# A change to a kernel

A Trainium2 kernel in raw Bass. Each change is traced through the code before it is run; then its result is given, and at the end why.

## The inputs

From the reference program:

~~~python
kernel_name = 'mk_vit_tower_postln_d2_tok_img1024_r4_194d34'
~~~

The reference program's inputs, by name, type and shape:

~~~text
x: float32 [8, 256, 64, 2]
L0_tok_log_dt: float32 [256]
L0_tok_inv_A_real: float32 [256, 64]
L0_tok_A_imag: float32 [256, 64]
L0_tok_B_ri: float32 [256, 64, 2]
L0_attn_Wqkv: float32 [256, 768]
L0_attn_Wout: float32 [256, 256]
L0_attn_head_scales: float32 [8]
L0_attn_head_dirs: float32 [8, 3]
L0_ffn_ln_g: float32 [256]
L0_ffn_ln_b: float32 [256]
L0_ffn_wq: float32 [256, 256]
L0_ffn_wk: float32 [256, 256]
L0_ffn_wv: float32 [256, 256]
L0_ffn_wo: float32 [256, 256]
L0_ffn_gate_w: float32 [8, 256]
L0_ffn_w1: float32 [8, 256, 1024]
L0_ffn_b1: float32 [8, 1024]
L0_ffn_w2: float32 [8, 1024, 256]
L0_ffn_b2: float32 [8, 256]
L1_attn_Wq: float32 [256, 128]
L1_attn_Wk: float32 [256, 128]
L1_attn_Wv: float32 [256, 256]
L1_attn_Wgk1: float32 [256, 16]
L1_attn_Wgk2: float32 [16, 128]
L1_attn_bgk2: float32 [128]
L1_attn_Wg: float32 [256, 256]
L1_attn_Wo: float32 [256, 256]
L1_attn_gw: float32 [64]
L1_ffn_W1: float32 [8, 256, 1024]
L1_ffn_b1: float32 [8, 1024]
L1_ffn_W2: float32 [8, 1024, 256]
L1_ffn_b2: float32 [8, 256]
L1_ffn_Wg: float32 [256, 8]
L1_ffn_bg: float32 [8]
~~~

## The kernel

This version passes the check below. Parts that the changes do not touch are left out, as marked.

~~~python
import numpy as np
from contextlib import ExitStack
import concourse.bass as bass
from concourse import mybir
fp32 = mybir.dt.float32
f32r = mybir.dt.float32r
bf16 = mybir.dt.bfloat16
i32 = mybir.dt.int32
u32 = mybir.dt.uint32
ALU = mybir.AluOpType
ACT = mybir.ActivationFunctionType
AX = mybir.AxisListType
P = 128
B, T, D = 8, 256, 256
N_STATE = 64
# ... lines 16 to 18 left out
class Counted:
    def __init__(self, eng, sem):
        self.eng, self.sem, self.n = eng, sem, 0
    def mark(self, ins):
        self.n += 1
        ins.then_inc(self.sem, 1)
        return ins
    def step(self, ins):
        self.mark(ins)
        self.eng.wait_ge(self.sem, self.n)
    def sync(self):
        if self.n:
            self.eng.wait_ge(self.sem, self.n)
class Weights:
    def __init__(self, nc, ctx, whole, io):
        def sb(name, shape):
            return ctx.enter_context(nc.sbuf_tensor(name, shape, fp32))
        def rows_view(ap):
            return ap.rearrange("(c p) n -> p c n", p=P)
        self.loaded = whole.enter_context(nc.semaphore("weights_loaded"))
# ... lines 39 to 50 left out
        def w_in(dst, src):
            self.loads.append((dst, src))
# ... lines 53 to 57 left out
        for dst, n in ((self.wq1, "wq"), (self.wk1, "wk"), (self.wv1, "wv"), (self.wo1, "wo")):
            w_in(dst[:, :, :], rows_view(io[f"L0_ffn_{n}"]))
# ... lines 60 to 71 left out
class Constants:
    PARTS = {"q_hi": (0, 2), "q_lo": (1, 3), "k_hi": (0, 3), "k_lo": (1, 2)}
    N_POOL, N_ONES = 12, 5
    def __init__(self, nc, ctx, whole):
        def sb(name, shape, dt=fp32):
            return ctx.enter_context(nc.sbuf_tensor(name, shape, dt))
        self.in_place, self.ready = whole.enter_context(nc.semaphore("c_in_place")), whole.enter_context(nc.semaphore("c_ready"))
# ... lines 79 to 90 left out
    def by_pool(self, pool, g, ident):
        done = self.in_place
        g.memset(self.onesr[:, :], 1.0).then_inc(done, 1)
        g.tensor_copy(self.identb[:, :], ident[:, :]).then_inc(done, 1)
# ... lines 95 to 105 left out
                        base=0, pattern=[[1, P]], channel_multiplier=-1).then_inc(done, 1)
        g.affine_select(out=self.mask_g[:, :], in_=self.mask_g[:, :], compare_op=ALU.is_ge, fill=0.0,
                        base=0, pattern=[[1, P]], channel_multiplier=-1).then_inc(done, 1)
        g.memset(self.v0[:, :, :, 32:33], 1.0).then_inc(self.ones_col, 1)
        for buf in range(2):
            for kt in range(2):
                g.memset(self.vpad[:, buf, kt, :, 8:9], 1.0).then_inc(self.ones_col, 1)
        pool.wait_ge(self.ones_col, self.N_ONES)
    def by_vector(self, dve, v, ident, wt):
        s = Counted(dve, self.steps)
        gp, gq, row_of, head_rows = self.gp, self.gq, self.row_of, self.head_rows
        dve.wait_ge(wt.loaded, 16 * len(wt.loads))
        wq = wt.wqkv0[:, :, 0:D].rearrange("p c (h k) -> p c h k", h=8)
        for c in range(DC):
            s.step(v.tensor_tensor(gp[:, c], wq[:, c, :, 0:3], wt.dirs[:, :, :], ALU.mult))
            s.step(v.tensor_reduce(gq[:, c, :], gp[:, c], AX.X, ALU.add))
            s.step(v.tensor_tensor(gq[:, c, :], gq[:, c, :], wt.hsc[:, :], ALU.mult))
            s.step(v.tensor_tensor(gp[:, c], wt.dirs[:, :, :],
                                   gq[:, c, :].unsqueeze(2).to_broadcast([P, 8, 3]), ALU.mult))
            s.step(v.tensor_scalar(wt.wqkv0[:, c, 0:D], wt.wqkv0[:, c, 0:D], 32 ** -0.5, None, ALU.mult))
            s.step(v.tensor_tensor(wq[:, c, :, 0:3], wq[:, c, :, 0:3], gp[:, c], ALU.add))
        s.step(v.tensor_scalar(wt.wq1[:, :, :], wt.wq1[:, :, :], 8 ** -0.5, None, ALU.mult))
        s.mark(v.tensor_reduce(row_of[:, :], ident[:, :].rearrange("p (j r) -> p r j", j=4), AX.X, ALU.add))
        for k in self.spread:
            s.mark(v.memset(self.spread[k][:, :].bitcast(fp32), 0.0))
        s.sync()
        s.mark(v.tensor_tensor(head_rows[:, :], row_of[:, 0:4:2], row_of[:, 1:4:2], ALU.add))
        for k, parts in self.PARTS.items():
            for part in parts:
                s.mark(v.tensor_copy(self.spread[k][:, :].rearrange("p (h q d) -> p h q d", h=4, q=4)[:, :, part, :],
                                     row_of[:, :].rearrange("p (h d) -> p h d", h=4)))
        s.sync()
        dve.wait_ge(self.in_place, 1)
        for i in range(2):
            s.mark(v.tensor_scalar(self.pick[:, i, :], self.onesr[:, 0:P], head_rows[:, i:i + 1], None, ALU.mult))
        s.sync()
        dve.sem_inc(self.ready, 1)
def s4_tokens(nc, ctx, whole, x, log_dt, inv_a_real, a_imag, b_ri, h0, ident, xs, weights, consts):
    CH, HF, NB, NA = B, T // P, 64, 4
    HP, GT = P, 32
    GROUPS = ((0, 32), (32, 32), (64, 32), (96, 16), (112, 16))
    NG = len(GROUPS)
    M = CH * NA
    J = P // M
    TI = GT // J
    def tokens_of(g):
# ... lines 152 to 158 stand in the diff
    exi = sb("s4_exi", [P, 2 + HF * N_STATE], i32)
# ... lines 160 to 168 stand in the diff
    dk = [sb(f"s4_dk{i}", [P, 2, HP]) for i in range(8)]
    dk2 = sb("s4_sq", [P, HP])
# ... lines 171 to 177 stand in the diff
    ps_out = ps[3:5]
    def factor(k):
        return ps[k // 2][:, k % 2 * 2 * HP:(k % 2 + 1) * 2 * HP].rearrange("p (i t) -> p i t", i=2)
# ... lines 181 to 219 stand in the diff
        shp = [P, tokens, n]
        dr, di = (d[:, i, :].unsqueeze(2).to_broadcast(shp) for i in range(2))
        u = [t1[:, i, 0:tokens * n].rearrange("p (t n) -> p t n", n=n) for i in range(2)]
        w = second[:, 0:tokens * n].rearrange("p (t n) -> p t n", n=n)
        s.mark(v.tensor_tensor(u[0], src[0], dr, ALU.mult))
        s.mark(v.tensor_tensor(u[1], src[0], di, ALU.mult))
        s.step(v.tensor_tensor(w, src[1], di, ALU.mult))
        s.step(v.tensor_tensor(dst[0], u[0], w, ALU.subtract))
        s.step(v.tensor_tensor(w, src[1], dr, ALU.mult))
        s.step(v.tensor_tensor(dst[1], u[1], w, ALU.add))
    with nc.Block() as block:
        @block.sync
        def _(sp):
            sp.dma_start(ea[:, 0:HF], log_dt).then_inc(loaded, 16)
            sp.dma_start(ea[:, HF:].rearrange("p (f n) -> p f n", f=HF),
                         inv_a_real.rearrange("(f p) n -> p f n", p=P)).then_inc(loaded, 16)
# ... lines 236 to 242 stand in the diff
            for n in range(HF * NG - 1):
                g, f = n // HF, n % HF
                sp.wait_ge(copied, n + 1)
                for j in range(J):
                    ti = GROUPS[g][1] // J
                    t0 = f * P + GROUPS[g][0] + j * ti
                    sp.dma_start(h0[t0:t0 + ti].rearrange("t c (a b) -> (c a) t b", b=NB),
                                 out[n % 4][j * M:(j + 1) * M, 0:ti, :]).then_inc(stored[n % 4], 16)
            for k in range(4):
                sp.wait_ge(stored[k], 16 * J * len(range(k, NG * HF, 4)))
        @block.gpsimd
        def _(pool):
            nc.gpsimd.memset(ident[:, :], 0.0).then_inc(constants, 1)
            pool.wait_ge(constants, 1)
            nc.gpsimd.affine_select(out=ident[:, :], in_=ident[:, :], compare_op=ALU.not_equal, fill=1.0,
# ... lines 258 to 288 stand in the diff
        @block.vector
        def _(dve):
            s = Counted(dve, steps)
            v = nc.vector
            dve.wait_ge(loaded, 16 * NLOAD)
            y, r, kf = ex
            s.step(v.tensor_scalar(y[:, :], ea[:, :], -87.0, 88.0, ALU.max, ALU.min))
            s.step(v.tensor_scalar(exi[:, :], y[:, :], 1.4426950408889634, None, ALU.mult))
            s.step(v.tensor_copy(kf[:, :], exi[:, :]))
            s.step(v.scalar_tensor_tensor(r[:, :], kf[:, :], -0.693359375, y[:, :], ALU.mult, ALU.add))
            s.step(v.scalar_tensor_tensor(r[:, :], kf[:, :], 2.12194440e-4, r[:, :], ALU.mult, ALU.add))
            s.step(v.tensor_scalar(y[:, :], r[:, :], 1 / 5040, None, ALU.mult))
            for c in (1 / 720, 1 / 120, 1 / 24, 1 / 6, 1 / 2, 1.0):
                s.step(v.scalar_tensor_tensor(y[:, :], y[:, :], c, r[:, :], ALU.add, ALU.mult))
            s.step(v.tensor_scalar(exi[:, :], kf[:, :], 127.0, float(1 << 23), ALU.add, ALU.mult))
            s.step(v.scalar_tensor_tensor(ea[:, :], y[:, :], 1.0, exi[:, :].bitcast(fp32), ALU.add, ALU.mult))
            a, b, m, dn, w = q
            for f in range(HF):
                s.mark(v.tensor_scalar(a[:, f, :], ea[:, HF + f * N_STATE:HF + (f + 1) * N_STATE],
                                       ea[:, f:f + 1], -0.5, ALU.mult, ALU.mult))
                s.mark(v.tensor_scalar(b[:, f, :], aim[:, f, :], ea[:, f:f + 1], 0.5, ALU.mult, ALU.mult))
            s.sync()
            s.mark(v.tensor_tensor(m[:, :, :], b[:, :, :], b[:, :, :], ALU.mult))
            s.step(v.tensor_scalar(dn[:, :, :], a[:, :, :], -1.0, 1.0, ALU.mult, ALU.add))
            s.mark(v.tensor_tensor(dn[:, :, :], dn[:, :, :], dn[:, :, :], ALU.mult))
            s.step(v.tensor_tensor(w[:, :, :], a[:, :, :], a[:, :, :], ALU.mult))
            s.mark(v.tensor_tensor(dn[:, :, :], dn[:, :, :], m[:, :, :], ALU.add))
            s.step(v.tensor_tensor(w[:, :, :], w[:, :, :], m[:, :, :], ALU.add))
            s.mark(v.reciprocal(dn[:, :, :], dn[:, :, :]))
            s.step(v.tensor_scalar(w[:, :, :], w[:, :, :], -1.0, 1.0, ALU.mult, ALU.add))
            s.mark(v.tensor_tensor(da[:, 0, :, :], w[:, :, :], dn[:, :, :], ALU.mult))
            s.mark(v.scalar_tensor_tensor(da[:, 1, :, :], b[:, :, :], 2.0, dn[:, :, :], ALU.mult, ALU.mult))
            s.sync()
            dve.sem_inc(discrete, 1)
            s.mark(v.memset(p8[:, 0, :, 0:1], 1.0))
            s.mark(v.memset(p8[:, 1, :, 0:1], 0.0))
            dve.wait_ge(da_turned, 1)
            s.step(v.tensor_copy(dk[0][:, :, :], ps[4][:, 0:2 * P].rearrange("p (i t) -> p i t", i=2)))
            dve.sem_inc(squares, 1)
            for k in range(7):
                cur, nxt = dk[k], dk[k + 1]
                s.mark(v.tensor_tensor(dk2[:, :], cur[:, 1, :], cur[:, 1, :], ALU.mult))
                s.step(v.tensor_tensor(nxt[:, 0, :], cur[:, 0, :], cur[:, 0, :], ALU.mult))
                s.mark(v.tensor_tensor(nxt[:, 0, :], nxt[:, 0, :], dk2[:, :], ALU.subtract))
                s.step(v.scalar_tensor_tensor(nxt[:, 1, :], cur[:, 0, :], 2.0, cur[:, 1, :], ALU.mult, ALU.mult))
                dve.sem_inc(squares, 1)
            for k in range(3):
                n = 1 << k
                dve.wait_ge(factors, 2 * (k // 2) + 2)
                powers_of(v, s, [p8[:, i, :, n:2 * n] for i in range(2)], [p8[:, i, :, 0:n] for i in range(2)], factor(k),
                          HP, n)
            dve.sem_inc(eighths, 1)
            dve.wait_ge(factors, 6)
            for g in range(NG):
                pg, tok, count = pw[g % 2][:, :, 0:GROUPS[g][1]], tokens_of(g), GROUPS[g][1]
                if g >= 2:
                    dve.wait_ge(banks_full, g - 1)
                for k in range(3, 6):
                    n = 1 << k
                    if k == 4:
                        dve.wait_ge(heads_in, g + 1)
                    base = [p8[:, i, tok, :] if k == 3 else pg[:, i, :, 0:n] for i in range(2)]
                    powers_of(v, s, [pg[:, i, :, n:2 * n] for i in range(2)], base, factor(k)[:, :, tok], count, n)
                dve.sem_inc(powers, 1)
            dve.wait_ge(constants, 2)
            consts.by_vector(dve, v, ident, weights)
# ... lines 355 to 373 stand in the diff
                nc.scalar.copy(pw[g % 2][:, :, 0:GROUPS[g][1], 0:N8], p8[:, :, tokens_of(g), :]).then_inc(heads_in, 1)
            def negate(g):
                act.wait_ge(strides, g + 1)
# ... lines 377 to 385 stand in the diff
            negate(0)
            for g in range(NG):
                if g + 1 < NG:
# ... lines 389 to 395 stand in the diff
                    if n >= 4:
                        act.wait_ge(stored[n % 4], 16 * J * (n // 4))
                    ti = GROUPS[g][1] // J
                    nc.scalar.copy(out[n % 4][:, 0:ti, :],
                                   ps_out[f][:, 0:ti * NB].rearrange("p (t b) -> p t b", b=NB))\
                        .then_inc(copied, 1)
            n = HF * NG - 1
            act.wait_ge(copied, n + 1)
            for j in range(J):
                ti = GROUPS[-1][1] // J
                t0 = P + GROUPS[-1][0] + j * ti
                act.dma_start(h0[t0:t0 + ti].rearrange("t c (a b) -> (c a) t b", b=NB),
                              out[n % 4][j * M:(j + 1) * M, 0:ti, :]).then_inc(stored[n % 4], 16)
# ... lines 409 to 429 stand in the diff
                if g:
                    pe.wait_ge(copied, HF * g)
                ti = GROUPS[g][1] // J
                for i in range(ti):
                    for part in range(2):
                        for j in range(J):
                            t = j * ti + i
                            for f in range(HF):
                                rows = slice(64 * f, 64 * f + 64)
                                lhs = csn[g % 2][rows, t] if part else cs[g % 2][rows, 0, t]
                                last = nc.tensor.matmul(
                                    ps_out[f][j * M:(j + 1) * M, i * NB:(i + 1) * NB],
                                    lhs.rearrange("p c a -> p (c a)"), pw[g % 2][rows, part, t, :],
                                    start=part == 0, stop=part == 1)
                last.then_inc(banks_full, 1)
class Signals:
    def __init__(self, nc, ctx, prefix):
        self.nc, self.ctx, self.prefix, self.all = nc, ctx, prefix, {}
    def __call__(self, name):
        if name not in self.all:
            self.all[name] = self.ctx.enter_context(self.nc.semaphore(f"{self.prefix}_{name}"))
        return self.all[name]
    def runs(self):
        numbers = sorted(x.num for x in self.all.values())
        starts = [n for n in numbers if n - 1 not in numbers]
        ends = [n + 1 for n in numbers if n + 1 not in numbers]
        return [range(a, b) for a, b in zip(starts, ends)]
def rsqrt_steps(s, v, x, y, a):
    s.step(v.tensor_scalar(y.bitcast(i32), x.bitcast(i32), 1, None, ALU.logical_shift_right))
    s.step(v.tensor_scalar(y.bitcast(i32), y.bitcast(i32), -1.0, float(0x5F3759DF), ALU.mult, ALU.add))
    for _ in range(3):
        s.step(v.scalar_tensor_tensor(a, y, -0.5, y, ALU.mult, ALU.mult))
        s.step(v.tensor_tensor(a, a, x, ALU.mult))
        s.step(v.scalar_tensor_tensor(y, a, 1.5, y, ALU.add, ALU.mult))
PAIRS = B // 2
NTB = 4
TOK = NTB * P
F0 = 1024
FT0 = F0 // P
E_IT = 2
NHG, DK, DV = 4, 32, 64
ST_LAG = 5
AV_LAG = ST_LAG + 1
MT_LAG = 1
PT_RING = 6
# ... lines 475 to 492 left out
class Plan:
# ... lines 494 to 555 left out
    def needs(self, work):
        needs = {side: [[] for _ in slots] for side, slots in work.items()}
# ... lines 558 to 576 left out
    def schedule(self, work, needs):
        tail = {side: [0.0] * len(slots) for side, slots in work.items()}
        moved = True
        while moved:
            moved = False
            for side, slots in work.items():
                for k in reversed(range(len(slots))):
                    pe, dve, act, linked, _ = slots[k]
# ... lines 585 to 597 left out
        while any(at[side] < len(work[side]) for side in work):
            ready = []
            for side in work:
# ... lines 601 to 604 left out
                count = len(takes.split())
                held = self.tickets[len(self.tickets) - 2:] if count == 2 else self.tickets[-2:-1] if count else []
                if any(at[s] <= n and s != side for s, n, _, _ in held):
# ... lines 608 to 610 left out
            _, side = min((t, side) for begin, t, side in ready if begin <= soon)
            begin = next(b for b, _, s in ready if s == side)
# ... lines 613 to 641 left out
class BankUses:
    def __init__(self, tickets):
        self.at, self.freed, self.fills = {}, [], []
        act, dve, fills = ({"a": 0, "b": 0} for _ in range(3))
        for side, _, name, p in tickets:
# ... lines 647 to 669 left out
def main_loop(nc, ctx, whole, io, h0, x3, ident, weights, consts):
    plan = Plan()
    uses = BankUses(plan.tickets)
    def sb(name, shape, dt=fp32, c=ctx):
        return c.enter_context(nc.sbuf_tensor(name, shape, dt))
# ... lines 675 to 685 left out
    rs = {s: [sb(f"rs{i}_{s}", [P, 16]) for i in range(3)] for s in "ab"}
# ... lines 687 to 701 left out
    dr = sb("dr", [P, 2])
# ... lines 703 to 714 left out
    ps = [scores_ps[:, 0, :], scores_ps[:, 1, :], turned_ps[:, 0, :], turned_ps[:, 1, :]] + \
        [ctx.enter_context(nc.psum_tensor(f"ps{i}", [P, 512], fp32)) for i in range(4, 8)]
# ... lines 717 to 727 left out
    def acted(eng, name, p):
        side, n, _ = uses.done(name, p)
        eng.wait_ge(sg("y_act_" + side), n)
    def added(eng, name, p):
        side, _, n = uses.done(name, p)
# ... lines 733 to 738 left out
    def _(sp):
        def load_ha(i):
            p = HA_USES[i][1]
            for bb in range(2):
                sp.dma_start(ha[:, 2 * bb:2 * bb + 2, :],
                             h0[:, p + PAIRS * bb, :].rearrange("(k p) d -> p k d", p=P)).then_inc(sg("ha_in"), 16)
        def load_w(p, i):
            if 4 * p + i >= 2:
                q, k = divmod(4 * p + i - 2, 4)
                filled(sp, (f"up{k // 2}3", f"down{k // 2}1")[k % 2], q)
            dst, sem, _ = w_slot(p, i)
            name = ("L0_ffn_w1", "L0_ffn_w2")[i % 2]
            sp.dma_start(dst.rearrange("p (c n) -> p c n", n=(F0, D)[i % 2]),
                         rows_view(io[name][E_IT * p + i // 2])).then_inc(sem, 16)
        def load_b2(p):
            for e in range(E_IT):
                sp.dma_start(b2b[:, e, :], io["L0_ffn_b2"][E_IT * p + e].partition_broadcast(P))\
                    .then_inc(sg("b2_in"), 16)
        def pause(n):
            for _ in range(n):
                yield
        def x_stream():
            for s in range(len(plan.slots)):
                if s == plan.start["X0", 1] + 7 + AV_LAG:
                    sp.wait_ge(sg("av_done"), plan.base["X0", 1] + 16)
# ... lines 764 to 766 left out
        def next_ha(stage, p, last):
            i = HA_USES.index((stage, p)) + 1
            if i < len(HA_USES):
                filled(sp, last, p)
# ... lines 771 to 779 left out
        def b_stream():
            for p in range(PAIRS):
# ... lines 782 to 787 left out
                if more:
                    sp.wait_ge(sg("b2_used"), p + 1)
# ... lines 790 to 798 left out
                sp.wait_ge(sg("h3"), p + 1)
                for bb in range(2):
                    sp.dma_start(x3[p + PAIRS * bb].rearrange("(k p) d -> p k d", p=P),
# ... lines 802 to 804 left out
        sp.dma_start(b1r[:, :], io["L0_ffn_b1"].rearrange("e (c p) -> (e c) p", p=P)).then_inc(sg("b1_in"), 16)
        load_b2(0)
        plan.weave(x_stream(), a_stream(), b_stream())
        sp.wait_ge(sg("x3_out"), 32 * PAIRS)
    @block.gpsimd
    def _(pool):
# ... lines 811 to 830 left out
    def _(pe):
# ... lines 832 to 883 left out
        def add_maxima(v):
# ... lines 885 to 889 left out
            else:
                mm(bank[:, :].rearrange("p (k n) -> p k n", k=2), which, rows.unsqueeze(1).to_broadcast([32, 2, T]),
                   start=False, stop=True, skip_group_check=True).then_inc(sg("st_full"), 1)
        def mask_blocks(bank, mask, signal):
            mm(bank[:, :].rearrange("p (b k) -> p b k", b=2)[:, :, 0:P], identb[:, :],
               mask[:, :].unsqueeze(1).to_broadcast([P, 2, P]), start=False, stop=True,
               skip_group_check=True).then_inc(sg(signal), 1)
        norms_asked, rows_asked = [0], [0]
        def maxima_t(group):
# ... lines 899 to 903 left out
            for qb in range(2):
                last = tr(ps[5][:, T + qb * P:T + (qb + 1) * P], mx_hl[:, group % 2, qb, :].bitcast(fp32), ident[:, :])
# ... lines 906 to 928 left out
        def outputs_t(u):
# ... lines 930 to 934 left out
            for qb in range(2):
                last = tr(ps[5][:, qb * P:(qb + 1) * P], acc[u.step % 2][:, qb * P:(qb + 1) * P], ident[:, :])
# ... lines 937 to 971 left out
        def transposes(src, name, p):
            for c in range(DC):
                bank = take(f"{name}{c}", p)
                for tb in range(NTB):
                    last = tr(bank[:, tb * P:(tb + 1) * P], src[:, tb, c * P:(c + 1) * P], ident[:, :])
# ... lines 977 to 982 left out
        def tokens(name, p, w, n, side):
# ... lines 984 to 989 left out
        def project(p, name, src, w, side):
            transposes(src, name + "_t", p)
# ... lines 992 to 994 left out
            for n in range(2):
                tokens(f"{name}_{n}", p, w, n, side)
                yield
        def y3(p):
# ... lines 999 to 1006 left out
            for n in range(2):
                tokens(f"v{n}", p, wt.wqkv0[:, :, 2 * D:], n, "a")
                yield
        def y2(p):
            pe.wait_ge(sg("norm"), plan.norms["X0", p])
            yield from project(p, "p0", heads_out["X0"], wt.wout0, "a")
            for _ in range(3):
# ... lines 1014 to 1019 left out
            for n, (t, w) in enumerate(((0, wt.wq1), (0, wt.wk1), (1, wt.wq1), (1, wt.wk1))):
                features(f"n{n}", p, w[:, :, t * P:(t + 1) * P], "a")
                yield
            for n in range(2):
                tokens(f"w{n}", p, wt.wv1, n, "a")
# ... lines 1025 to 1043 left out
        def y1a(p):
# ... lines 1045 to 1051 left out
            for e in range(E_IT):
                mv_ = [tt["b"][:, c, :].rearrange("p (b k t) -> p k b t", b=2, k=2)[:, e] for c in range(DC)]
                w1, sem, count = w_slot(p, 2 * e)
                w1 = w1.rearrange("p (c n) -> p c n", c=DC)
                pe.wait_ge(sem, count)
# ... lines 1057 to 1064 left out
                w2, sem, count = w_slot(p, 2 * e + 1)
                w2 = w2.rearrange("p (c n) -> p c n", c=FT0)
                pe.wait_ge(sem, count)
# ... lines 1068 to 1078 left out
        def y1b(p):
            for _ in range(2):
# ... lines 1081 to 1104 left out
            for bb in range(2):
                last = tr(bank[:, bb * P:(bb + 1) * P], ks[:, 2 * bb * P:(2 * bb + 1) * P], ident[:, :])
# ... lines 1107 to 1139 left out
            for _ in range(3):
# ... lines 1141 to 1143 left out
            for _ in range(2):
# ... lines 1145 to 1155 left out
        tr(ps[0][:, 0:8 * FT0], b1r[:, :], ident[0:8 * FT0, 0:8 * FT0]).then_inc(sg("b1_full"), 1)
        plan.weave(x_stream(), a_stream(), b_stream())
    @block.scalar
    def _(act):
        sc = nc.scalar
        def x_stream():
            for s in range(len(plan.slots)):
                u = plan.last(s, MT_LAG)
                if u and u.ends_group:
# ... lines 1165 to 1167 left out
                    sc.copy(mrow[:, u.group % 2, :], ps[5][:, T:]).then_inc(sg("mrow"), 1)
                u = plan.last(s, AV_LAG + 1)
                if u and u.ends_quad:
# ... lines 1171 to 1173 left out
                    sc.copy(acc[u.step % 2][:, :], ps[4][:, 0:T]).then_inc(sg("acc"), 1)
# ... lines 1175 to 1188 left out
        def turned(name, p, side):
            sc.copy(tt[side][:, 0, :], full(name + "_t0", p)[:, :]).then_inc(sg("y_act_" + side), 1)
        def pause(n):
            for _ in range(n):
                yield
        def y3(p):
# ... lines 1195 to 1198 left out
            for t in range(2):
                sc.copy(qk0[p][:, 0, t, :], full(f"q{t}", p)[:, :]).then_inc(sg("y_act_a"), 1)
# ... lines 1201 to 1203 left out
            for n in range(2):
                sc.copy(v0[p][:, 2 * n:2 * n + 2, :, 0:32],
                        full(f"v{n}", p)[:, :].rearrange("p (b h d) -> p b h d", b=2, h=8)).then_inc(sg("y_act_a"), 1)
                yield
        def y2(p):
# ... lines 1209 to 1213 left out
            for n in range(4):
                sc.copy(nat[("q_hi", "k_hi")[n % 2]][:, n // 2, :], full(f"n{n}", p)[:, :]).then_inc(sg("y_act_a"), 1)
                yield
            for n in range(2):
# ... lines 1218 to 1221 left out
                sc.copy(v1[:, third, :, :], full(f"w{n}", p)[:, :].rearrange("p (b d) -> p b d", b=2))\
# ... lines 1223 to 1225 left out
        def spreading(p, bb):
            if half_free(p, bb):
                act.wait_ge(sg("st_full"), half_free(p, bb))
            for j in (0, 2):
                for which, dst in (("q", q1), ("k", k1)):
                    sc.copy(dst[:, bb, j::4, :],
# ... lines 1232 to 1254 left out
        def y1b(p):
# ... lines 1256 to 1258 left out
            sc.copy(u1[:, :], full("u", p)[0:16, :]).then_inc(sg("y_act_b"), 1)
            yield from pause(2)
            for tb in range(NTB):
                bank = full(f"vg{tb}", p)
                sc.copy(vg[:, tb, :], bank[:, 0:D]).then_inc(sg("y_act_b"), 1)
                sc.copy(ob[:, tb, :], bank[:, D:]).then_inc(sg("y_act_b"), 1)
# ... lines 1265 to 1269 left out
                if tb == 3:
# ... lines 1271 to 1273 left out
                    sc.activation(dr[:, :], dr[:, :], ACT.Exp).then_inc(sg("g_decay"), 1)
# ... lines 1275 to 1283 left out
            sc.copy(kT[:, :, :], full("kt", p)[:, 0:2 * P].rearrange("p (b k) -> p b k", b=2)).then_inc(sg("y_act_b"), 1)
            yield from pause(4)
            for bb in range(2):
                bank = full(f"o{bb}", p)
                sc.activation(tt["b"][:, bb, :], bank[:, :], ACT.Square).then_inc(sg("y_act_b"), 1)
                sc.copy(yb["b"][:, 2 * bb:2 * bb + 2, :], bank[:, :].rearrange("p (b d) -> p b d", b=2))\
# ... lines 1290 to 1305 left out
        sc.copy(b1c[:, :], ps[0][:, 0:8 * FT0]).then_inc(sg("b1_in_place"), 1)
        plan.weave(x_stream(), a_stream(), b_stream())
    @block.vector
    def _(dve):
        v = nc.vector
        def x_stream():
# ... lines 1312 to 1319 left out
            def split(u):
# ... lines 1321 to 1331 left out
                for b in range(2):
                    rows = mx_hl[:, i, b, :].rearrange("p (g r) -> p r g", g=4)
                    raw = mx[:, i, b, :].rearrange("p (e g) -> p e g", e=2)
                    v.tensor_tensor(rows[:, 1:5:2], raw, rows[:, 0:4:2].bitcast(fp32), ALU.subtract)\
                        .then_inc(sg("mx_split"), 1)
            def normalise(u):
# ... lines 1338 to 1344 left out
                v.tensor_tensor(heads_out[u.kind][:, 2 * u.bb:2 * u.bb + 2, h * u.dim:(h + q) * u.dim]
                                .rearrange("p b (h d) -> p b h d", h=q), o[:, :, :, 0:u.dim],
                                rc[:, 0:2 * q].rearrange("p (b h) -> p b h", b=2).unsqueeze(3)
                                .to_broadcast([P, 2, q, u.dim]), ALU.mult).then_inc(sg("norm"), 1)
# ... lines 1349 to 1362 left out
        def pause(n):
            for _ in range(n):
# ... lines 1365 to 1367 left out
        def normalised(side, dst, root):
            for tb in range(NTB):
                s.mark(v.tensor_scalar(dst[:, tb, :], yb[side][:, tb, :], mv[side][:, tb, 0:1], root[:, tb:tb + 1],
                                       ALU.subtract, ALU.mult))
# ... lines 1372 to 1383 left out
        def add_projection(name, p, n, resid, normed, side):
            v.tensor_tensor(yb[side][:, 2 * n:2 * n + 2, :],
                            full(f"{name}_{n}", p)[:, :].rearrange("p (b d) -> p b d", b=2),
                            resid[:, 2 * n:2 * n + 2, :], ALU.add).then_inc(sg("y_dve_" + side), 1)
            added(dve, f"{name}_{n}", p)
# ... lines 1389 to 1403 left out
        def y2(p):
# ... lines 1405 to 1428 left out
            for n in range(4):
                w, bank = "qk"[n % 2], full(f"n{n}", p)
                acted(dve, f"n{n}", p)
                v.tensor_tensor(nat[w + "_lo"][:, n // 2, :], bank[:, :], nat[w + "_hi"][:, n // 2, :].bitcast(fp32),
                                ALU.subtract).then_inc(sg("y_dve_a"), 1)
# ... lines 1434 to 1436 left out
        def spreading(p, bb):
            if half_free(p, bb):
                dve.wait_ge(sg("st_full"), half_free(p, bb))
            for j in (1, 3):
                for which, dst in (("q", q1), ("k", k1)):
                    v.tensor_copy(dst[:, bb, j::4, :],
# ... lines 1443 to 1475 left out
        def y1b(p):
# ... lines 1477 to 1494 left out
            s.step(v.tensor_tensor(gm, gm, ge, ALU.subtract))
# ... lines 1496 to 1502 left out
            for tb in range(NTB):
                s.mark(v.tensor_scalar(gz[:, tb * P:(tb + 1) * P], gG[:, tb * P:(tb + 1) * P], mid[tb], None,
                                       ALU.subtract))
            for bb in range(2):
                s.mark(v.tensor_tensor(dr[:, bb:bb + 1], mid[2 * bb + 1], mid[2 * bb], ALU.subtract))
# ... lines 1508 to 1519 left out
            for h2 in range(NHG // 2):
                for h_ in (2 * h2, 2 * h2 + 1):
                    v.tensor_tensor(g4[:, h_, :].rearrange("p (b t) -> p b t", b=NTB),
                                    full(f"at{h_}", p)[:, :].rearrange("p (b t) -> p b t", b=NTB),
                                    mask_g[:, :].unsqueeze(1).to_broadcast([P, NTB, P]), ALU.mult)\
# ... lines 1525 to 1527 left out
            for bb in range(2):
                for h_ in range(NHG):
                    r = slice(h_ * DK, (h_ + 1) * DK)
                    v.tensor_scalar(sd[r, bb, h_ * DV:(h_ + 1) * DV], bank[r, bb * D + h_ * DV:bb * D + (h_ + 1) * DV],
                                    dr[r, bb:bb + 1], None, ALU.mult).then_inc(sg("y_dve_b"), 1)
            yield
            s.step(v.tensor_tensor(ob[:, :, :].rearrange("p t (h d) -> p (t h) d", d=DV),
                                   ob[:, :, :].rearrange("p t (h d) -> p (t h) d", d=DV),
                                   wt.gwb[:, :].unsqueeze(1).to_broadcast([P, NTB * NHG, DV]), ALU.mult))
# ... lines 1537 to 1545 left out
            s.step(v.tensor_tensor(yb["b"][:, :, :].rearrange("p t (h d) -> p (t h) d", d=DV),
                                   yb["b"][:, :, :].rearrange("p t (h d) -> p (t h) d", d=DV),
                                   rs["b"][1][:, :].unsqueeze(2).to_broadcast([P, NTB * NHG, DV]), ALU.mult))
# ... lines 1549 to 1570 left out
def expert_mixture(nc, ctx, io, x3, xs, ys, out, ident):
    NTB = B * T // P
    E, F = 8, 1024
    FT = F // P
    GRP, NG = 4, NTB // 4
    TILES = xs.shape[0] // P
# ... lines 1577 to 1579 left out
    def sb(name, shape, dt=fp32):
        return ctx.enter_context(nc.sbuf_tensor(name, shape, dt))
# ... lines 1582 to 1596 left out
    before, ones = sb("x_before", [P, P]), sb("x_ones", [P, P])
    lo, pr, eq, oh1, oh2, both, sa, sc_ = (sb(f"x_{n}", [P, NTB, E])
                                          for n in ("lo", "pr", "eq", "oh1", "oh2", "both", "sa", "sc"))
# ... lines 1600 to 1607 left out
    ps = [ctx.enter_context(nc.psum_tensor(f"x_ps{i}", [P, 512], fp32)) for i in range(8)]
    with nc.Block() as block:
        @block.sync
        def _(sp):
            for g in range(NG):
                sp.dma_start(acc[:, g * GRP:(g + 1) * GRP, :],
                             x3[2 * g:2 * g + 2].rearrange("b (k p) d -> p (b k) d", p=P)).then_inc(sg(f"x_in{g}"), 16)
            sp.dma_start(wg[:, :, :], io["L1_ffn_Wg"].rearrange("(c p) e -> p c e", p=P)).then_inc(sg("small"), 16)
            sp.dma_start(bg[:, :], io["L1_ffn_bg"].partition_broadcast(P)).then_inc(sg("small"), 16)
            sp.dma_start(b1r[:, :], io["L1_ffn_b1"].rearrange("e (c p) -> (e c) p", p=P)).then_inc(sg("small"), 16)
            for e in range(E):
                sp.dma_start(w1[:, e], io["L1_ffn_W1"][e].rearrange("(c p) n -> p c n", p=P)).then_inc(sg("w_in"), 16)
                sp.dma_start(w2[:, e], io["L1_ffn_W2"][e].rearrange("(c p) n -> p c n", p=P)).then_inc(sg("w_in"), 16)
            sp.dma_start(b2b[:, :, :], io["L1_ffn_b2"].partition_broadcast(P)).then_inc(sg("w_in"), 16)
            sp.wait_ge(sg("scattered"), 16 * 2 * NTB)
            def load_tile(i):
                if i >= XR:
                    sp.wait_ge(sg("xt_full"), i - XR + 1)
                sp.dma_start(xt[:, i % XR, :], xs[i * P:(i + 1) * P, :]).then_inc(sg(f"xt_in{i % XR}"), 16)
            for i in range(XR - 1):
                load_tile(i)
            for i in range(TILES):
                if i + XR - 1 < TILES:
                    load_tile(i + XR - 1)
                sp.wait_ge(sg("y"), i + 1)
                sp.dma_start(ys[i * P:(i + 1) * P, :], y[:, i % 2, :]).then_inc(sg(f"y_out{i % 2}"), 16)
            for g in range(NG):
                sp.wait_ge(sg("normed"), GRP * (g + 1))
                sp.dma_start(out[2 * g:2 * g + 2].rearrange("b (k p) d -> p (b k) d", p=P),
                             acc[:, g * GRP:(g + 1) * GRP, :]).then_inc(sg("stored"), 16)
            sp.wait_ge(sg("stored"), 16 * NG)
        @block.gpsimd
        def _(pool):
# ... lines 1641 to 1650 left out
            for g_ in range(NG):
                pool.wait_ge(sg(f"x_in{g_}"), 16)
# ... lines 1653 to 1666 left out
        def _(pe):
            mm, tr = nc.tensor.matmul, nc.tensor.transpose
            def group_t(g):
                pe.wait_ge(sg(f"x_in{g}"), 16)
                if g >= 2:
                    for c in range(DC):
                        pe.wait_ge(sg(f"xT{c}"), g - 1)
                for c in range(DC):
                    for k in range(GRP):
                        last = tr(ps[g % 2 * 2 + c][:, k * P:(k + 1) * P], acc[:, g * GRP + k, c * P:(c + 1) * P],
                                  ident[:, :])
                    last.then_inc(sg("xT_full"), 1)
            def scores(g):
                for c in range(DC):
                    pe.wait_ge(sg(f"xT{c}"), g + 1)
# ... lines 1682 to 1689 left out
            tr(ps[6][:, 0:E * FT], b1r[:, :], ident[0:E * FT, 0:E * FT]).then_inc(sg("b1_full"), 1)
# ... lines 1691 to 1699 left out
            def rows_t(i):
# ... lines 1701 to 1703 left out
                for c in range(DC):
                    last = tr(ps[6 + i % 2][:, c * P:(c + 1) * P], xt[:, i % XR, c * P:(c + 1) * P], ident[:, :])
# ... lines 1706 to 1737 left out
        def _(act):
            sc = nc.scalar
            for g in range(NG):
# ... lines 1741 to 1743 left out
                sc.copy(xTr[:, g % 2, 0, :], ps[g % 2 * 2][:, :]).then_inc(sg("xT0"), 1)
            act.wait_ge(sg("b1_full"), 1)
            sc.copy(b1c[:, :], ps[6][:, 0:E * FT]).then_inc(sg("b1"), 1)
# ... lines 1747 to 1750 left out
            def rows_in(i):
# ... lines 1752 to 1754 left out
                sc.copy(xtT[:, i % 2, :, :], ps[6 + i % 2][:, 0:D].rearrange("p (c t) -> p c t", c=DC))\
# ... lines 1756 to 1771 left out
        def _(dve):
            v = nc.vector
            s = Counted(dve, sg("dve_steps"))
            shape = [P, NTB, E]
            def over(ap):
                return ap.unsqueeze(2).to_broadcast(shape)
# ... lines 1778 to 1785 left out
            s.step(v.tensor_tensor(lo[:, :, :], ps[4][:, 0:NTB * E].rearrange("p (t e) -> p t e", e=E),
                                   bg[:, :].unsqueeze(1).to_broadcast(shape), ALU.add))
            s.step(v.tensor_reduce(m1[:, :], lo[:, :, :], AX.X, ALU.max))
            v.tensor_tensor(lo[:, :, :], lo[:, :, :], over(m1[:, :]), ALU.subtract).then_inc(sg("shifted"), 1)
# ... lines 1790 to 1793 left out
            for m, oh in ((m1, oh1), (m2, oh2)):
                s.step(v.tensor_reduce(m[:, :], pr[:, :, :], AX.X, ALU.max))
                s.step(v.tensor_tensor(eq[:, :, :], pr[:, :, :], over(m[:, :]), ALU.is_equal))
                s.step(v.tensor_tensor(eq[:, :, :], eq[:, :, :], rank[:, :].unsqueeze(1).to_broadcast(shape),
                                       ALU.mult))
                s.step(v.tensor_reduce(ix[:, :], eq[:, :, :], AX.X, ALU.min))
                s.step(v.tensor_tensor(oh[:, :, :], rank[:, :].unsqueeze(1).to_broadcast(shape), over(ix[:, :]),
# ... lines 1801 to 1804 left out
            v.tensor_tensor(both[:, :, :], oh1[:, :, :], oh2[:, :, :], ALU.add).then_inc(sg("both"), 1)
            v.tensor_tensor(m2[:, :], m2[:, :], m1[:, :], ALU.subtract).then_inc(sg("two"), 1)
# ... lines 1807 to 1814 left out
            src, dst = sa, sc_
            for d in (1, 2, 4, 8):
                s.mark(v.tensor_copy(dst[:, 0:d, :], src[:, 0:d, :]))
                s.step(v.tensor_tensor(dst[:, d:, :], src[:, d:, :], src[:, 0:NTB - d, :], ALU.add))
                src, dst = dst, src
            s.step(v.tensor_scalar(cnti[:, :], src[:, NTB - 1, :], float(P - 1), None, ALU.add))
# ... lines 1821 to 1828 left out
            s.step(v.tensor_tensor(cnt[:, :], a[:, :], cnt[:, :], ALU.subtract))
            s.step(v.tensor_scalar(cnt[:, :], cnt[:, :], float(P), None, ALU.mult))
            s.step(v.tensor_tensor(src[:, :, :], src[:, :, :], total, ALU.subtract))
            s.step(v.tensor_tensor(src[:, :, :], src[:, :, :], inside, ALU.add))
            s.step(v.tensor_tensor(src[:, :, :], src[:, :, :], cnt[:, :].unsqueeze(1).to_broadcast(shape), ALU.add))
            for k, oh in enumerate((oh1, oh2)):
                s.step(v.tensor_tensor(oh[:, :, :], oh[:, :, :], src[:, :, :], ALU.mult))
                s.step(v.tensor_reduce(slotf[:, k, :], oh[:, :, :], AX.X, ALU.add))
            v.tensor_copy(slot[:, :, :], slotf[:, :, :]).then_inc(sg("slots"), 1)
            s.step(v.tensor_tensor(past[:, :, :], a[0:1, :].unsqueeze(1).to_broadcast([1, TILES, E]),
# ... lines 1839 to 1861 left out
            for tb in range(1, NTB, 2):
# ... lines 1863 to 1873 left out
                if tb % GRP == GRP - 1:
# ... lines 1875 to 1882 left out
                    for k in range(g.start, g.stop):
                        v.tensor_scalar(acc[:, k, :], acc[:, k, :], mv[:, k, 0:1], rs[1][:, k % GRP:k % GRP + 1],
                                        ALU.subtract, ALU.mult).then_inc(sg("normed"), 1)
                    dve.wait_ge(sg("normed"), g.stop)
def two_layers(nc, io, out):
    h0 = nc.dram_tensor("h0", (T, B, D), fp32).ap()
    x3 = nc.dram_tensor("x3", (B, T, D), fp32).ap()
    TOP, E = 2, 8
# ... lines 1891 to 1893 left out
    with ExitStack() as whole:
        ident = whole.enter_context(nc.sbuf_tensor("ident", [P, P], fp32))
        with ExitStack() as layers:
            weights = Weights(nc, layers, whole, io)
            consts = Constants(nc, layers, whole)
            with ExitStack() as ctx:
                s4_tokens(nc, ctx, whole, io["x"], io["L0_tok_log_dt"], io["L0_tok_inv_A_real"],
                          io["L0_tok_A_imag"], io["L0_tok_B_ri"], h0, ident, xs, weights, consts)
            with ExitStack() as ctx:
                main_loop(nc, ctx, whole, io, h0, x3, ident, weights, consts)
        with ExitStack() as ctx:
            expert_mixture(nc, ctx, io, x3, xs, ys, out, ident)
_UNUSED = ("L0_ffn_gate_w",)
def kernel(**inputs):
# ... lines 1908 to 1911 left out
    for name, value in inputs.items():
# ... lines 1913 to 1918 left out
        io[name] = nc.dram_tensor(f"in_{name}", a.shape, mybir.dt.from_np(a.dtype), kind="ExternalInput").ap()
# ... lines 1920 to 1922 left out
~~~

## The check

Each version is built for the chip and then run in the instruction-level simulator with its race detector on. The run must end, and the outputs must be finite and agree with the reference within bounds. A version can fail by a data race, a semaphore race, a deadlock, NaN or inf, wrong values, a read of memory that it has not written, or a refusal by the build. The simulator fills memory that was never written with NaN and refuses most reads of bytes that still belong to an earlier tile.

## Change 1, to the kernel above

~~~diff
--- before.py
+++ after.py
@@ -152,7 +152,7 @@
         return slice(GROUPS[g][0], GROUPS[g][0] + GROUPS[g][1])
     def sb(name, shape, dt=fp32):
         return ctx.enter_context(nc.sbuf_tensor(name, shape, dt))
-    xin = sb("s4_x", [P, HF, CH, N_STATE, 2])
+    xin = sb("s4_x", [P, CH, HF, N_STATE, 2])
     bin_ = sb("s4_b", [P, HF, N_STATE, 2])
     ea = sb("s4_ea", [P, 2 + HF * N_STATE])
     ex = [sb(f"s4_ex{i}", [P, 2 + HF * N_STATE]) for i in range(3)]
@@ -160,9 +160,9 @@
     aim = sb("s4_aim", [P, HF, N_STATE])
     q = [sb(f"s4_q{i}", [P, HF, N_STATE]) for i in range(5)]
     da = sb("s4_da", [P, 2, HF, N_STATE])
-    cb = sb("s4_cb", [P, 2, CH, HF, N_STATE])
-    ct = [sb(f"s4_ct{i}", [P, HF, CH, N_STATE]) for i in range(2)]
-    cbt = sb("s4_cbt", [P, 2, CH, HP])
+    xT = sb("s4_xT", [P, 2, CH, HP])
+    bs = sb("s4_bs", [P, 2, HP, NA])
+    bt1, bt2 = sb("s4_bt1", [P, 2, HP, 2]), sb("s4_bt2", [P, 2, HP, 2])
     pw = [sb(f"s4_pw{i}", [P, 2, GT, NB]) for i in range(2)]
     cs = [sb(f"s4_cs{i}", [P, 2, GT, CH, NA]) for i in range(2)]
     csn = [sb(f"s4_csn{i}", [P, GT, CH, NA]) for i in range(2)]
@@ -171,7 +171,7 @@
     t1 = sb("s4_t1", [P, 2, GT * NB // 2])
     N8 = 8
     p8 = sb("s4_p8", [P, 2, HP, N8])
-    pt1, pt2 = sb("s4_pt1", [P, 2, GT, 2 * CH]), sb("s4_pt2", [P, 2, GT, 2 * CH])
+    pt1, pt2 = sb("s4_pt1", [P, 2, GT, CH, NA]), sb("s4_pt2", [P, 2, GT, CH, NA])
     out = [sb(f"s4_out{i}", [P, TI, NB]) for i in range(4)]
     ps = [ctx.enter_context(nc.psum_tensor(f"s4_ps{i}", [P, 512], fp32)) for i in range(5)]
     second = ctx.enter_context(nc.psum_tensor("s4_second", [P, 1024], fp32))
@@ -181,39 +181,22 @@
     def sem(n):
         return whole.enter_context(nc.semaphore(n))
     zero = sb("s4_zero", [P, D])
-    loaded, x_loaded, zeroed, doubled = (sem(f"s4_{n}") for n in ("loaded", "x_loaded", "zeroed", "doubled"))
-    prepared, transposed, columns = sem("s4_prepared"), sem("s4_transposed"), sem("s4_columns")
+    loaded, x_loaded, zeroed = (sem(f"s4_{n}") for n in ("loaded", "x_loaded", "zeroed"))
+    b_turned, b_heads, transposed, columns = (sem(f"s4_{n}") for n in ("b_turned", "b_heads", "transposed", "columns"))
     squares, powers, strides, negated = (sem(f"s4_{n}") for n in ("squares", "powers", "strides", "negated"))
     banks_full, copied = sem("s4_banks_full"), sem("s4_copied")
     factors, eighths, heads_in = sem("s4_factors"), sem("s4_eighths"), sem("s4_heads_in")
-    firsts, discrete, da_turned = sem("s4_firsts"), sem("s4_discrete"), sem("s4_da_turned")
+    discrete, da_turned = sem("s4_discrete"), sem("s4_da_turned")
     stored = [sem(f"s4_stored{i}") for i in range(4)]
     steps, psteps, constants = sem("s4_steps"), sem("s4_psteps"), sem("s4_constants")
     NLOAD = 4
     NT = 2 * CH
-    xr, xi = xin[:, :, :, :, 0], xin[:, :, :, :, 1]
-    shape = [P, HF, CH, N_STATE]
-    br, bi = (bin_[:, :, :, i].unsqueeze(2).to_broadcast(shape) for i in range(2))
-    def cb_part(i):
-        return cb[:, i].rearrange("p c f n -> p f c n")
-    def cmul(v, s, temps, dst, src, d, n):
-        tokens = d.shape[2]
-        shp = [P, tokens] + n
-        dr, di = d[:, 0, :], d[:, 1, :]
-        for _ in n:
-            dr, di = dr.unsqueeze(len(dr.shape)), di.unsqueeze(len(di.shape))
-        dr, di = dr.to_broadcast(shp), di.to_broadcast(shp)
-        size = 1
-        for k in n:
-            size *= k
-        u, w = ([t[:, i, 0:tokens, 0:size] for i in range(2)] for t in temps)
-        if len(n) > 1:
-            u = [z.rearrange("p t (a c) -> p t a c", a=n[0]) for z in u]
-            w = [z.rearrange("p t (a c) -> p t a c", a=n[0]) for z in w]
-        s.mark(v.tensor_tensor(u[0], src[0], dr, ALU.mult))
-        s.mark(v.tensor_tensor(w[0], src[1], di, ALU.mult))
-        s.mark(v.tensor_tensor(u[1], src[0], di, ALU.mult))
-        s.step(v.tensor_tensor(w[1], src[1], dr, ALU.mult))
+    def cmul(v, s, temps, dst, src, d):
+        u, w = temps
+        s.mark(v.tensor_tensor(u[0], src[0], d[0], ALU.mult))
+        s.mark(v.tensor_tensor(w[0], src[1], d[1], ALU.mult))
+        s.mark(v.tensor_tensor(u[1], src[0], d[1], ALU.mult))
+        s.step(v.tensor_tensor(w[1], src[1], d[0], ALU.mult))
         s.mark(v.tensor_tensor(dst[0], u[0], w[0], ALU.subtract))
         s.step(v.tensor_tensor(dst[1], u[1], w[1], ALU.add))
     def powers_of(v, s, dst, src, d, tokens, n):
@@ -236,7 +219,7 @@
             sp.dma_start(aim[:, :, :], a_imag.rearrange("(f p) n -> p f n", p=P)).then_inc(loaded, 16)
             sp.dma_start(bin_[:, :, :, :], b_ri.rearrange("(f p) n r -> p f n r", p=P)).then_inc(loaded, 16)
             for f in range(HF):
-                sp.dma_start(xin[:, f].rearrange("p c n r -> p c (n r)"),
+                sp.dma_start(xin[:, :, f].rearrange("p c n r -> p c (n r)"),
                              x[:, f * P:(f + 1) * P].rearrange("c p n r -> p c (n r)")).then_inc(x_loaded, 16)
             for dst, src in weights.loads:
                 sp.dma_start(dst, src).then_inc(weights.loaded, 16)
@@ -258,31 +241,28 @@
                                     base=0, pattern=[[-1, P]], channel_multiplier=1).then_inc(constants, 1)
             g_ = nc.gpsimd
             s = Counted(pool, psteps)
-            pool.wait_ge(loaded, 16 * NLOAD)
-            pool.wait_ge(x_loaded, 16 * HF)
-            pool.wait_ge(squares, 8)
-            g_.tensor_scalar(bin_[:, :, :, :], bin_[:, :, :, :], 2.0, None, ALU.mult).then_inc(doubled, 1)
-            pool.wait_ge(doubled, 1)
-            for i, (u, w, op) in enumerate(((br, bi, ALU.subtract), (bi, br, ALU.add))):
-                s.mark(g_.tensor_tensor(cb_part(i), xr, u, ALU.mult))
-                s.step(g_.tensor_tensor(ct[i][:, :, :, :], xi, w, ALU.mult))
-                g_.tensor_tensor(cb_part(i), cb_part(i), ct[i][:, :, :, :], op).then_inc(prepared, 1)
             nc.gpsimd.memset(zero[:, :], 0.0).then_inc(constants, 1)
             pool.wait_ge(constants, 3)
             rows = xs.shape[0] // P
             pool.dma_start(xs.rearrange("(p r) d -> p r d", p=P),
                            zero[:, :].unsqueeze(1).to_broadcast([P, rows, D])).then_inc(zeroed, 16)
+            pool.wait_ge(squares, 8)
+            pool.wait_ge(b_heads, 2)
+            for k, n in ((6, 1), (7, 2)):
+                cmul(g_, s, [[t[:, i, :, 0:n] for i in range(2)] for t in (bt1, bt2)],
+                     [bs[:, i, :, n:2 * n] for i in range(2)], [bs[:, i, :, 0:n] for i in range(2)],
+                     [dk[k][:, i, :].unsqueeze(2).to_broadcast([P, HP, n]) for i in range(2)])
+            pool.wait_ge(columns, 4)
             for g in range(NG):
-                cg, tok, count = cs[g % 2], tokens_of(g), GROUPS[g][1]
+                tok, count = tokens_of(g), GROUPS[g][1]
+                shape = [P, count, CH, NA]
                 if g >= 2:
                     pool.wait_ge(banks_full, g - 1)
                     pool.wait_ge(negated, g - 1)
-                pool.wait_ge(firsts, 2 * (g + 1))
-                cg = cg[:, :, 0:count]
-                cmul(g_, s, (pt1, pt2), [cg[:, i, :, :, 1] for i in range(2)], [cg[:, i, :, :, 0] for i in range(2)],
-                     dk[6][:, :, tok], [CH])
-                cmul(g_, s, (pt1, pt2), [cg[:, i, :, :, 2:4] for i in range(2)],
-                     [cg[:, i, :, :, 0:2] for i in range(2)], dk[7][:, :, tok], [CH, 2])
+                cmul(g_, s, [[t[:, i, 0:count] for i in range(2)] for t in (pt1, pt2)],
+                     [cs[g % 2][:, i, 0:count] for i in range(2)],
+                     [xT[:, i, :, tok].rearrange("p c t -> p t c").unsqueeze(3).to_broadcast(shape) for i in range(2)],
+                     [bs[:, i, tok, :].unsqueeze(2).to_broadcast(shape) for i in range(2)])
                 pool.sem_inc(strides, 1)
             consts.by_pool(pool, g_, ident)
             pool.wait_ge(zeroed, 16)
@@ -355,19 +335,17 @@
         @block.scalar
         def _(act):
             nc.scalar.preload_act_table_set("natural_log_exp_and_others")
+            act.wait_ge(b_turned, 1)
+            for i in range(2):
+                nc.scalar.mul(bs[:, i, :, 0], ps[4][:, (2 + i) * P:(3 + i) * P], 2.0).then_inc(b_heads, 1)
+            for k in range(4):
+                act.wait_ge(transposed, k + 1)
+                nc.scalar.copy(xT[:, k // 2, k % 2 * 4:k % 2 * 4 + 4, :],
+                               ps[k][:, :].rearrange("p (c t) -> p c t", c=4)).then_inc(columns, 1)
+            act.wait_ge(columns, 4)
             for k in range(6):
                 act.wait_ge(squares, k + 1)
                 nc.scalar.copy(factor(k), dk[k][:, :, :]).then_inc(factors, 1)
-            for k in range(4):
-                act.wait_ge(transposed, k + 1)
-                nc.scalar.copy(cbt[:, k // 2, k % 2 * 4:k % 2 * 4 + 4, :],
-                               ps[3 + k % 2][:, :].rearrange("p (c t) -> p c t", c=4)).then_inc(columns, 1)
-            def first_columns(g):
-                if g >= 2:
-                    act.wait_ge(banks_full, g - 1)
-                for i in range(2):
-                    nc.scalar.copy(cs[g % 2][:, i, 0:GROUPS[g][1], :, 0],
-                                   cbt[:, i, :, tokens_of(g)].rearrange("p c t -> p t c")).then_inc(firsts, 1)
             def first_powers(g):
                 if g >= 2:
                     act.wait_ge(banks_full, g - 1)
@@ -377,9 +355,6 @@
                 if g >= 2:
                     act.wait_ge(banks_full, g - 1)
                 nc.scalar.mul(csn[g % 2][:, 0:GROUPS[g][1]], cs[g % 2][:, 1, 0:GROUPS[g][1]], -1.0).then_inc(negated, 1)
-            act.wait_ge(columns, 4)
-            for g in range(2):
-                first_columns(g)
             act.wait_ge(eighths, 1)
             for g in range(2):
                 first_powers(g)
@@ -389,7 +364,6 @@
                     negate(g + 1)
                 act.wait_ge(banks_full, g + 1)
                 if g + 2 < NG:
-                    first_columns(g + 2)
                     first_powers(g + 2)
                 for f in range(HF):
                     n = HF * g + f
@@ -409,21 +383,25 @@
         @block.tensor
         def _(pe):
             pe.wait_ge(constants, 2)
+            pe.wait_ge(loaded, 16 * NLOAD)
+            for i in range(2):
+                last = nc.tensor.transpose(ps[4][:, (2 + i) * P:(3 + i) * P], bin_[:, :, :, i].rearrange("p f n -> p (f n)"),
+                                           ident[:, :])
+            last.then_inc(b_turned, 1)
+            pe.wait_ge(x_loaded, 16 * HF)
+            for n in range(NT):
+                last = nc.tensor.transpose(ps[n // 4][:, n % 4 * P:(n % 4 + 1) * P],
+                                           xin[:, n % CH, :, :, n // CH].rearrange("p f n -> p (f n)"), ident[:, :])
+                if n % 4 == 3:
+                    last.then_inc(transposed, 1)
             pe.wait_ge(discrete, 1)
             for i in range(2):
                 last = nc.tensor.transpose(ps[4][:, i * P:(i + 1) * P], da[:, i].rearrange("p f n -> p (f n)"),
                                            ident[:, :])
             last.then_inc(da_turned, 1)
-            for k in range(NT // 4):
-                pe.wait_ge(prepared, k // 2 + 1)
-                pe.wait_ge(squares, 1)
-                if k >= 2:
-                    pe.wait_ge(columns, k - 1)
-                for n in range(4 * k, 4 * k + 4):
-                    last = nc.tensor.transpose(ps[3 + k % 2][:, (n % 4) * P:(n % 4 + 1) * P],
-                                               cb[:, n // CH, n % CH].rearrange("p f n -> p (f n)"), ident[:, :])
-                last.then_inc(transposed, 1)
             pe.wait_ge(columns, 4)
+            pe.wait_ge(b_heads, 2)
+            pe.wait_ge(squares, 1)
             for g in range(NG):
                 pe.wait_ge(powers, g + 1)
                 pe.wait_ge(negated, g + 1)
~~~

### Trace

1. The hunks, in order.
- `xin` becomes `[P, CH, HF, N_STATE, 2]`.
- `cb`, `ct`, `cbt` go; `xT`, `bs`, `bt1`, `bt2` come.
- `pt1`, `pt2` grow to `[P, 2, GT, CH, NA]`.
- Semaphores `doubled`, `prepared`, `firsts` go; `b_turned`, `b_heads` come; `cmul` takes ready-made operands.
- The x load writes `xin[:, :, f]`.
- GpSimd: builds `bs[..., 1:4]`, then `cs` from `xT` and `bs`.
- ScalarE: reads `ps[4][:, 256:512]` into `bs[..., 0]`, copies `ps[0..3]` into `xT`, then fills `factor(k)`; `first_columns` goes.
- TensorE: two `bin_` transposes into `ps[4]`, sixteen `xin` transposes into `ps[0..3]`, then the `da` transposes into `ps[4][:, 0:256]`; new waits before the group loop.

2. Space. At 4 bytes an element, `cb` + `ct` + `cbt` held 8 + 8 + 8 KiB per partition. `xT` is 8 KiB, `bs` 4 KiB, `bt1` and `bt2` 2 KiB each, and `pt1`, `pt2` grow by 4 KiB each: 24 KiB against 24 KiB. PSUM tensors are unchanged.

3. Operands. `xin[:, n % CH, :, :, n // CH]` has f step 128 elements and n step 2 with count 64; 64 × 2 = 128, so `(f n)` merges into 128 elements of step 2. `bin_[:, :, :, i]` has the same steps and merges too. Each transpose writes 128 fp32 columns inside one bank. The load destination `xin[:, :, f]` merges `(n r)` into 128 contiguous elements, with c step 256, and matches the source shape `[P, 8, 128]`. The GpSimd operands have three free dims at most (t, c, a) and all lie in SBUF. The ScalarE `mul` reads PSUM and writes `[P, 128]` at step 4 in SBUF. Whether the builder accepts a strided transpose input sits in no printed line.

4. Values. Before: `cb = x · 2B` as a complex product, then columns a = 1 by `dk[6]` and a = 2, 3 by `dk[7]`. After: `bs[..., 0] = 2B` transposed, k = 6, n = 1 gives `bs[..., 1]`, k = 7, n = 2 gives `bs[..., 2:4]`, and `cs = xT · bs`. The product is the same up to rounding. Transpose n = 0..7 carries the real part of c = n, n = 8..15 the imaginary part; bank k = n // 4 goes to `xT[:, k // 2, k % 2 * 4 ...]`: k = 1 is real, c = 4..7 (n = 4..7), and k = 2 is imaginary, c = 0..3 (n = 8..11). The indices agree.

5. Banks `ps[0..3]`. `transposed` rises at n = 3, 7, 11, 15 to 1, 2, 3, 4, each on the last write of its bank, and ScalarE waits `transposed, k + 1` before reading `ps[k]` while TensorE has moved to another bank. `factor(k)` lies in `ps[0..2]`: is it overwritten before the copies finish? `act.wait_ge(columns, 4)` stands between them. `ps[3]` is `ps_out[0]`, and `pe.wait_ge(columns, 4)` precedes its first matmul.

6. GpSimd waits. `dk[6]`, `dk[7]`: `squares` is 1 after `dk[0]` and 8 after the seventh squaring, met by `pool.wait_ge(squares, 8)`. `bs[..., 0]` is covered by `b_heads, 2`, and `xT` by `columns, 4`. Each `cmul` ends in `s.step`, whose count covers all six instructions, so `bt1`, `bt2`, `pt1`, `pt2` and `bs` are settled before the next call. For g = 2, `banks_full, 1` and `negated, 1` free `cs[0]`; for g = 4 the values are 3 and 3. `constants` still goes 1, 2, 3 behind GpSimd's own waits; the line between the two `ident` instructions and the third increment brings only two increments that can meet `constants, 2` before the `zero` memset, which step 7 examines.

7. `constants`, a closer look. Increment 2 is the `affine_select` on `ident`, increment 3 the `zero` memset. The removed block put `pool.wait_ge(doubled, 1)` and `s.step` between them; now the memset directly follows the `affine_select` with no wait. `pe.wait_ge(constants, 2)` is meant for the `affine_select`. Could the memset meet it instead? The Trainium skill, "GPSIMD Engine Reference", states that an instruction completes when all eight cores have finished and each core takes the next instruction after its share of the previous one, so the memset cannot complete before every core has ended its part of the `affine_select`. The count 2 therefore belongs to `ident`. A stricter reading by the detector remains possible and is not shown.

8. Bank `ps[4]`, one tensor of 512 fp32 columns, exactly one 2 KiB bank. Accesses before the group loop:
- TensorE writes columns 256:512, then `last.then_inc(b_turned, 1)`.
- ScalarE waits `b_turned, 1` and reads columns 256:384 and 384:512, raising `b_heads` to 1 and 2.
- TensorE waits `x_loaded, 32`, then `discrete, 1`, and writes columns 0:256.
- VectorE waits `da_turned, 1` and reads columns 0:256.
All cover 128 partitions.

9. Is the `da` write ordered after ScalarE's reads? TensorE's waits before it are `constants`, `loaded`, `x_loaded` and `discrete`. `discrete` comes from VectorE, which has waited only on `loaded` and its own `steps` by then. `pe.wait_ge(b_heads, 2)` stands after `last.then_inc(da_turned, 1)`, so it comes too late. No chain leads from ScalarE's two `mul` instructions to the `da` transposes. The Trainium skill, "PSUM — Partial Sum Buffer", states that two engines in one bank and quadrant collide even at disjoint columns, and that guards go by bank, not by address. Columns 256:512 against 0:256 do not separate them: the pair is an unordered bank conflict.

10. VectorE's read of `ps[4]` into `dk[0]` waits only on `da_turned`, which by step 9 carries nothing from `b_heads`. The same page counts a ScalarE read against a VectorE read as a collision, so this is a second unordered pair in the bank. In time the `mul` pair probably ends long before `discrete`, yet no semaphore states it.

11. Group loop and liveness. `b_heads, 2` and `squares, 1` free `ps[4]` as `ps_out[1]` before the first matmul. ScalarE's `factors` now follow `columns, 4`, which needs only `x_loaded`; `da_turned` needs only `discrete`; GpSimd's `strides` need `squares`, `b_heads`, `columns`. None of these waits points back at its waiter, so no cycle forms.

12. Weighing. Values, written-before-read coverage and liveness close in steps 4, 6 and 11. The missing order in `ps[4]` between ScalarE's reads and the `da` transposes holds on every schedule as a lack of synchronisation and is met early; VectorE's read follows it. The `constants` question ranks below, as does a refusal of the strided transpose input. A pass would need the detector to track PSUM by byte or by actual overlap in time. The forecast is a PSUM bank conflict.

Verdict before the run: it fails with a data race (chance of passing: 25 in 100).

### Result

The version failed with a data race.

~~~text
PsumBankConflict: PSUM bank conflict (core 0): PE WRITE(s4_ps4) and the earlier Activation READ(s4_ps4) both use PSUM bank 4, partitions 0-31, and nothing orders them: the earlier instruction is Activation instruction #2 and engine PE is only synchronized with Activation instructions through #0.
Prior Instruction I-591 : ACT Activation out=[dt.float32@s4_bs_set+512:[[1024, 128], [4, 128]]] in=[dt.float32@s4_ps4_set+384:[[512, 128], [1, 128]], 0, 2, 0] func=ActivationFunctionType.Identity  update:S[s4_b_heads]++1
Current Instruction I-685 :  PE Matmult wait:S[s4_discrete]>=1 out=[dt.float32@s4_ps4_set:[[512, 128], [1, 128]]] in=[dt.float32@ident_set:[[128, 128], [1, 128]], dt.float32@s4_da_set:[[256, 128], [1, 128]]] start_tensor_calc=True stop_tensor_calc=True is_transpose=True tile_size=(128, 128) tile_position=(0, 0) 
~~~

## Trying a fix

Step 9 found this fault. The message's Activation instruction #2 is the second `mul`, reading `s4_ps4` from column 384; the PE write, waiting on `s4_discrete`, is the first `da` transpose at column 0. The repair moves `pe.wait_ge(b_heads, 2)` ahead of that write.

~~~diff
--- before.py
+++ after.py
@@ -395,4 +395,5 @@
                 if n % 4 == 3:
                     last.then_inc(transposed, 1)
+            pe.wait_ge(b_heads, 2)
             pe.wait_ge(discrete, 1)
             for i in range(2):
@@ -401,5 +402,4 @@
             last.then_inc(da_turned, 1)
             pe.wait_ge(columns, 4)
-            pe.wait_ge(b_heads, 2)
             pe.wait_ge(squares, 1)
             for g in range(NG):
~~~

Both `mul` reads now precede the `da` writes, and `da_turned` carries that order to VectorE's read, which closes step 10's pair too. ScalarE needs only `b_turned` to raise `b_heads`, so no cycle forms, and no buffer or count changes. What remains is a fault hidden behind the first: the `constants` increments of step 7 or the strided operands on GpSimd. In `by_pool`, unwaited increments of `in_place` already pass, which makes the former unlikely. Chance of passing: 85 in 100.

The patched version passed the check.

The run confirms that the moved wait orders the `mul` reads before the `da` writes; the patched version was not run on a chip. It cures the fault and keeps the change whole. Neither of the two further faults feared before the run was reported. `dve.wait_ge(b_heads, 2)` before `dve.sem_inc(discrete, 1)` would also have ordered the pair, by way of VectorE.

## Why change 1 failed

The Trainium skill, "PSUM — Partial Sum Buffer", gives the rule: two engines in one bank and quadrant at the same time collide even at disjoint columns. On a chip an overlap would raise `PSUM_COLLISION` and could corrupt the values read into `bs`; whether the two overlap in time was not tested. The original kernel had no ScalarE read of `ps[4]` before `da_turned`.

The trace in hindsight. The forecast was right, and step 9 decided it. Two side statements are false as written, and neither touches the verdict. Step 6 puts all three `constants` increments behind GpSimd's own waits, but no wait stands between the second and the third, as step 7 itself says. Step 11's "needs only" leaves waits out: in TensorE's order `da_turned` also stands behind `constants`, `loaded` and `x_loaded`, and `columns, 4` behind `constants` and `loaded`. Step 10's second pair, against VectorE's `dk[0]` copy, is not reported; in the patched version `da_turned` orders it. Step 12's doubt is settled: for accesses to PSUM by two different engines the detector compares bank and quadrant, not bytes. The patched version keeps the strided transposes and the `zero` memset directly after the `affine_select`, so the doubts of steps 3 and 7 are settled for the checker, not for the chip.

To carry over. When a change puts a second result into unused columns of a PSUM bank, list every engine's access to that bank. For each two accesses by different engines to one quadrant, check that semaphores order them, directly or by way of another engine, with the wait before the later access and not after it; disjoint columns do not separate engines.
